# A change to a kernel

A Trainium2 kernel in raw Bass. Each change is traced through the code before it is run; then its result is given, and at the end why.

## The inputs

The reference program's inputs, by name, type and shape:

~~~text
x: float32 [3125, 32]
src: int32 [100000]
dst: int32 [100000]
edge_attr_3: float32 [100000, 3]
L0_gnn_w: float32 [4, 32, 32]
L0_gnn_fc_w: float32 [1, 64]
L0_gnn_fc_b: float32 [1]
L0_gnn_bias: float32 [32]
L1_gnn_Wq: float32 [32, 32]
L1_gnn_Wk: float32 [32, 32]
L1_gnn_Wv: float32 [32, 32]
L1_gnn_Wo: float32 [32, 32]
L2_gnn_W1: float32 [64, 32, 32]
L2_gnn_R1: float32 [32, 32]
L2_gnn_b1: float32 [32]
L2_gnn_g1: float32 [32]
L2_gnn_be1: float32 [32]
L2_gnn_W2: float32 [64, 32, 32]
L2_gnn_R2: float32 [32, 32]
L2_gnn_b2: float32 [32]
L2_gnn_g2: float32 [32]
L2_gnn_be2: float32 [32]
L2_gnn_W3: float32 [64, 32, 32]
L2_gnn_R3: float32 [32, 32]
L2_gnn_b3: float32 [32]
L2_gnn_g3: float32 [32]
L2_gnn_be3: float32 [32]
L3_gnn_Wq: float32 [4, 32, 32]
L3_gnn_Wk: float32 [4, 32, 32]
L3_gnn_Wv: float32 [4, 32, 32]
L3_gnn_Wout: float32 [32, 32]
~~~

## The kernel

This version passes the check below. Parts that the changes do not touch are left out, as marked.

~~~python
import concourse.bass as bass
from concourse import mybir
from contextlib import ExitStack
FP = mybir.dt.float32
BF = mybir.dt.bfloat16
I32 = mybir.dt.int32
U8 = mybir.dt.uint8
ALU = mybir.AluOpType
ACT = mybir.ActivationFunctionType
AX = mybir.AxisListType
P = 128
NODES = 3125
EDGES = 100000
F = 32
H = 4
NT = (NODES + P - 1) // P
LASTN = NODES - (NT - 1) * P
EP = 125
ET = EDGES // EP
EB = 8
SORTS = ET // EB
R = 8
MAXBLOCKS = (EDGES + R * NODES) // R
G = (MAXBLOCKS + P - 1) // P
NB = G * P
RING = 4
DUMMY = NT * P
BIG = 1.0e30
EPS = 1e-5
INV_D8 = 8 ** -0.5
INV_F = F ** -0.5
class Chain:
    def __init__(self, eng, sem):
        self.eng, self.sem, self.n = eng, sem, 0
    def __call__(self, ins):
        ins.then_inc(self.sem, 1)
        self.n += 1
        self.eng.wait_ge(self.sem, self.n)
    def add(self, ins):
        ins.then_inc(self.sem, 1)
        self.n += 1
    def sync(self):
        self.eng.wait_ge(self.sem, self.n)
def build(nc, A, out, D, upto=99):
    ctx = ExitStack()
    with ctx:
        def sb(name, shape, dt=FP):
            return ctx.enter_context(nc.sbuf_tensor(name, shape, dt))
        def sem(name):
            return ctx.enter_context(nc.semaphore(name))
        bank = [ctx.enter_context(nc.psum_tensor(f"bank{i}", [P, 512], FP)) for i in range(8)]
        ident = sb("ident", [P, P])
        identb = sb("identb", [P, P], BF)
        iota_i = sb("iota_i", [P, P], I32)
        iota_b = sb("iota_b", [P, P], BF)
        below = sb("below", [P, P])
        above = sb("above", [P, P])
        ones = sb("ones", [P, P])
        onesb = sb("onesb", [P, 1])
        work = sb("work", [P, 11808])
        pos_ = [0]
        def carve(n, dt=FP, parts=P):
            k = n if dt in (FP, I32) else (n + 1) // 2
            a = work[0:parts, pos_[0]:pos_[0] + k]
            pos_[0] += k
            return a if dt == FP else a.bitcast(dt)
        key_i = [carve(ET, I32, EP) for _ in range(2)]
        key_f = [carve(ET, FP, EP) for _ in range(2)]
        lo_b = [carve(ET, BF, EP) for _ in range(2)]
        hi_b = [carve(ET, BF, EP) for _ in range(2)]
        payload = carve(ET * 4, FP, EP).rearrange("p (t c) -> p t c", c=4)
# ... lines 72 to 75 left out
        def carve2(n, dt=FP, parts=P):
            k = n if dt in (FP, I32) else (n + 1) // 2
            a = conv[0:parts, cpos[0]:cpos[0] + k]
            cpos[0] += k
            return a if dt == FP else a.bitcast(dt)
        ohlo = [[carve2(EB * P, BF, EP).rearrange("p (j c) -> p j c", c=P) for _ in range(2)] for _ in range(2)]
        ohhi = [[carve2(EB * NT, BF, EP).rearrange("p (j c) -> p j c", c=NT) for _ in range(2)] for _ in range(2)]
        ohloT = [carve2(EB * EP).rearrange("p (j c) -> p j c", c=EP) for _ in range(2)]
        base_sb = [carve2(EB * NT).rearrange("p (j c) -> p j c", c=NT) for _ in range(2)]
        junk = carve2(2 * EB * EP, BF, EP).rearrange("p (j c) -> p j c", c=EP)
        keys_st = [sb(f"keys_st{u}", [EP, 2, EB]) for u in range(2)]
        lo_st = [sb(f"lo_st{u}", [EP, 2, EB], BF) for u in range(2)]
        hi_st = [sb(f"hi_st{u}", [EP, 2, EB], BF) for u in range(2)]
        rank_in = sb("rank_in", [EP, 2, EB])
        picked = carve2(2 * EB * NT, FP, EP).rearrange("p (k j) -> p k j", k=2)
        baseline = sb("baseline", [EP, 2, EB])
        pos_st = [sb(f"pos_st{u}", [EP, 2, EB], I32) for u in range(2)]
        pay_st = [sb(f"pay_st{u}", [EP, EB, 4]) for u in range(2)]
        srt_st = [sb(f"srt_st{u}", [EP, EB]) for u in range(2)]
        deg = [sb(f"deg{k}", [P, NT]) for k in range(2)]
        nblk = [sb(f"nblk{k}", [P, NT]) for k in range(2)]
        nblk_i = sb("nblk_i", [P, NT], I32)
        start = [sb(f"start{k}", [P, NT]) for k in range(2)]
        start_i = [sb(f"start_i{k}", [P, NT], I32) for k in range(2)]
        last_i = [sb(f"last_i{k}", [P, NT], I32) for k in range(2)]
        tot = sb("tot", [P, NT])
        zero = sb("zero", [P, 512])
        gate_in = sb("gate_in", [16, 1])
        gate_out = sb("gate_out", [16, 1])
        fill = sb("fill", [P, 1024, 4])
        s_load = sem("s_load"); s_const = sem("s_const"); s_pool = sem("s_pool")
        s_dve = sem("s_dve"); s_gate = sem("s_gate")
        s_fill = sem("s_fill"); s_filled = sem("s_filled"); s_keys = sem("s_keys")
        s_oh = sem("s_oh"); s_hist = sem("s_hist"); s_histall = sem("s_histall")
        s_nblk = sem("s_nblk"); s_prefix = sem("s_prefix"); s_start = sem("s_start")
        s_base0 = sem("s_base0"); s_flag = sem("s_flag")
        s_oh2 = sem("s_oh2"); s_T = sem("s_T"); s_ohT = sem("s_ohT"); s_key = sem("s_key")
        s_cp = [sem(f"s_cp{k}") for k in range(2)]; s_acc = [sem(f"s_acc{k}") for k in range(2)]
        s_look = sem("s_look"); s_rank = sem("s_rank"); s_pick = sem("s_pick"); s_bl = sem("s_bl"); s_pay = sem("s_pay")
        s_pos = sem("s_pos"); s_sc = [sem(f"s_sc{u}") for u in range(2)]
        hist = [bank[0][:, 0:NT], bank[1][:, 0:NT]]
        look = [bank[2][0:EP, k * 256:k * 256 + EB * NT].rearrange("p (j c) -> p j c", c=NT) for k in range(2)]
        keyrow = [[bank[3 + 2 * 0 + (j // 4)][0:EP, (j % 4) * 128:(j % 4) * 128 + EP] for j in range(EB)],
                  [bank[5 + (j // 4)][0:EP, (j % 4) * 128:(j % 4) * 128 + EP] for j in range(EB)]]
        trb = bank[7].bitcast(BF) if hasattr(bank[7], 'bitcast') else bank[7][:, :].bitcast(BF)
        x = sb("x", [P, NT, F])
        h = sb("h", [P, NT, F])
        hT = sb("hT", [F, NT * P])
        wide = sb("wide", [P, NT * P])
        comb = sb("comb", [P, G * 32])
        fill0 = comb[:, 0:1024]
        lnm = sb("lnm", [P, NT])
        lns = sb("lns", [P, NT])
        rcnt = sb("rcnt", [P, NT])
        eps = sb("eps", [P, 1])
        idx_a = sb("idx_a", [P, G + RING, R], I32)
        idx_c = sb("idx_c", [P, G + RING, R], I32)
        valid = sb("valid", [P, G, R])
# ... lines 134 to 180 left out
        bn = sb("bn", [F, 8])
        NW = 26
# ... lines 183 to 202 left out
        CH = [(c, min(4, NT - c)) for c in range(0, NT, 4)]
        NCH = len(CH)
        ATT = {0: 0, 1: 1, 5: 2}
        CONV = {2: 0, 3: 1, 4: 2}
        TABF = {0: 36, 1: 64, 2: F, 3: F, 4: F, 5: F}
        QF = {0: H, 1: F, 5: H * F}
        PF = {0: P, 1: F, 5: P}
        WAYS = {0: 2 * H, 1: 3 * F, 5: H * F}
        tabw = {l: sum(64 if m in ATT else 32 for m in range(l + 1)) for l in range(LAYERS)}
        def per(u):
            return G // 2 + (1 - u)
        def groups(eng, body):
            body(0, 0, 0)
            with eng.Fori(0, (G - 1) // 2) as i:
                body(2 * i + 1, 1, i)
                body(2 * i + 2, 0, i + 1)
        def ring(b):
            return (G - b + RING - 1) // RING
        def quads(eng, body, first=0):
            for g in range(first, 3):
                body(g, g % 2, g, 0)
            assert (G - 3) % RING == 0 and RING == 4
            with eng.Fori(0, (G - 3) // RING) as i:
                body(RING * i + 3, 1, 3, i)
                for b in range(3):
                    body(RING * i + 4 + b, b % 2, b, i + 1)
        def batches(eng, body):
            body(0, 0)
            body(1, 1)
            with eng.Fori(1, SORTS // 2) as i:
                for u in range(2):
                    body(2 * i + u, u)
        block = ctx.enter_context(nc.Block())
        @block.sync
        def _(sp):
# ... lines 238 to 240 left out
            with nc.allow_non_contiguous_dma(reason="single columns of a few small vectors"):
                W = []
# ... lines 243 to 269 left out
            for u in range(2):
                sp.wait_ge(s_sc[u], (SORTS // 2) * 2 * EB * 16)
            sp.wait_ge(s_flag, 2 * NT * 16)
            def load_groups(k):
# ... lines 274 to 289 left out
            def load_loc(k):
                sp.dma_start(loc[:, 0:NB], D[f"loc{k}"].rearrange("(a n) -> a n", a=1).to_broadcast([P, NB])).then_inc(s_samer, 16)
# ... lines 292 to 302 left out
            def blocks_out(l):
                w = PF[l] + H if l in ATT else F
                src = out_st if l in ATT else cout
                def store(g, u, o):
                    sp.wait_ge(s_outst, l * G + g + 1)
                    sp.dma_start(D[f"blk{l}"].rearrange("(g p) c -> g p c", p=P)[bass.ds(g, 1), :, :].rearrange("a p c -> (a p) c"),
                                 src[u][:, 0:w]).then_inc(s_outw[u], 16)
                def fetch(g, u, o):
                    k = 0 if l == 0 else 1
                    n0 = sp.value_load(D[f"first{k}"].rearrange("(a g) -> a g", a=1)[:, bass.ds(g, 1)], min_val=0, max_val=NODES - 1)
                    if not (isinstance(g, int) and g < 2):
                        sp.wait_ge(s_q, ATT[l] * G + g - 1)
                    sp.dma_start(window[u][:, 0:QF[l]], D[f"q{l}"][bass.ds(n0, P), :]).then_inc(s_win[u], 16)
                if l not in ATT:
                    groups(sp, store)
# ... lines 318 to 351 left out
            sp.wait_ge(s_xout, 32)
        @block.gpsimd
        def _(pool):
            c = Chain(pool, s_pool)
            c.add(nc.gpsimd.memset(ident[:, :], 0.0))
            c.add(nc.gpsimd.memset(below[:, :], 1.0))
            c.add(nc.gpsimd.memset(above[:, :], 1.0))
            c.add(nc.gpsimd.memset(ones[:, :], 1.0))
            c(nc.gpsimd.iota(iota_i[:, :], pattern=[[1, P]], base=0, channel_multiplier=0))
            nc.gpsimd.affine_select(out=ident[:, :], in_=ident[:, :], compare_op=ALU.not_equal, fill=1.0, base=0,
                                    pattern=[[-1, P]], channel_multiplier=1).then_inc(s_const, 1)
            nc.gpsimd.affine_select(out=below[:, :], in_=below[:, :], compare_op=ALU.is_gt, fill=0.0, base=0,
                                    pattern=[[-1, P]], channel_multiplier=1).then_inc(s_const, 1)
            nc.gpsimd.affine_select(out=above[:, :], in_=above[:, :], compare_op=ALU.is_gt, fill=0.0, base=0,
                                    pattern=[[1, P]], channel_multiplier=-1).then_inc(s_const, 1)
            nc.gpsimd.memset(gate_in[:, :], 0.0).then_inc(s_const, 1)
            nc.gpsimd.iota(sel_i[:, 0, :].rearrange("p (a b) -> p a b", a=H), pattern=[[1, H], [0, F]], base=0, channel_multiplier=-1).then_inc(s_const, 1)
            nc.gpsimd.iota(sel_i[:, 1, :].rearrange("p (a b) -> p a b", b=R), pattern=[[1, P // R], [0, R]], base=0, channel_multiplier=-1).then_inc(s_const, 1)
            nc.gpsimd.iota(mask_i, pattern=[[1, P // R], [0, 16]], base=0, channel_multiplier=0).then_inc(s_const, 1)
            nc.gpsimd.iota(prt_i[:, :], pattern=[[0, 1]], base=0, channel_multiplier=1).then_inc(s_const, 1)
            pool.wait_ge(s_const, 8)
            gates = [0]
            def gate(*waits):
                pool.wait_ge(s_gate, gates[0])
                for s, v in waits:
                    pool.wait_ge(s, v)
                nc.gpsimd.tensor_tensor(gate_out[:, :], gate_in[:, :], gate_in[:, :], ALU.add).then_inc(s_gate, 1)
                gates[0] = gates[0] + 1
            pool.wait_ge(s_filled, 64)
            pool.wait_ge(s_start, 2)
            for k in range(2):
                for t in range(NT):
                    n = P if t < NT - 1 else LASTN
                    pool.indirect_dma_start(
                        out=D[f"flags{k}"], out_offset=bass.IndirectOffsetOnAxis(ap=start_i[k][0:n, t:t + 1], axis=0),
                        in_=ones[0:n, 0:1], in_offset=None).then_inc(s_flag, 16)
            def scatter(g, u):
                gates[0] = g
                gate((s_pos, g + 1))
                for j in range(EB):
                    pool.indirect_dma_start(
                        out=D["slots1"], out_offset=bass.IndirectOffsetOnAxis(ap=pos_st[u][:, 1, j:j + 1], axis=0),
                        in_=pay_st[u][:, j, :], in_offset=None).then_inc(s_sc[u], 16)
                    pool.indirect_dma_start(
                        out=D["slots0"], out_offset=bass.IndirectOffsetOnAxis(ap=pos_st[u][:, 0, j:j + 1], axis=0),
                        in_=srt_st[u][:, j:j + 1], in_offset=None).then_inc(s_sc[u], 16)
            batches(pool, scatter)
            for l in range(LAYERS):
                def gather(g, u, b, o):
                    gates[0] = SORTS + l * G + g
                    need = [(s_stage, l * (G + RING) + g + 1)]
                    if isinstance(g, int) and g == 0:
                        need.append((s_tabw, tabw[l]))
                    gate(*need)
                    f = TABF[l]
                    for r in range(R):
                        pool.indirect_dma_start(
                            out=rows[b][:, r * f:(r + 1) * f], out_offset=None, in_=D[f"tab{l}"],
                            in_offset=bass.IndirectOffsetOnAxis(ap=idx_st[b][:, r:r + 1], axis=0)).then_inc(s_rows[b], 16)
                quads(pool, gather)
                pool.wait_ge(s_outw[0], 16 * (G // 2 + 1) * (l + 1))
                pool.wait_ge(s_outw[1], 16 * (G // 2) * (l + 1))
                if l == 1:
                    pool.wait_ge(s_slread, 1)
                w = PF[l] + H if l in ATT else F
                for t in range(NT):
                    pool.indirect_dma_start(
                        out=comb[:, t * w:(t + 1) * w], out_offset=None, in_=D[f"blk{l}"],
                        in_offset=bass.IndirectOffsetOnAxis(ap=last_i[0 if l == 0 else 1][:, t:t + 1], axis=0)).then_inc(s_comb, 16)
        @block.vector
        def _(dve):
            c = Chain(dve, s_dve)
            v = nc.vector
            v.memset(fill[:, :, 1:4], 0.0).then_inc(s_fill, 1)
# ... lines 426 to 429 left out
            c.add(v.tensor_copy(identb[:, :], ident[:, :]))
            c.add(v.tensor_copy(iota_b[:, :], iota_i[:, :]))
            c(v.memset(onesb[:, :], 1.0))
            v.memset(x[:, NT - 1, :], 0.0).then_inc(s_xpad, 1)
            c.add(v.memset(eps[:, :], EPS))
            c.add(v.memset(idx_a[:, G:, :], 0))
            c(v.memset(idx_c[:, G:, :], 0))
            c.add(v.tensor_single_scalar(sel[:, :, :], sel_i[:, :, :], 0.0, op=ALU.is_equal))
            c(v.tensor_copy(part_f[:, :], prt_i[:, :]))
            c(v.tensor_single_scalar(prt_i[:, :], prt_i[:, :], R.bit_length() - 1, op=ALU.arith_shift_right))
            c(v.tensor_copy(prt_f[:, :], prt_i[:, :]))
            c(v.tensor_scalar(mask[:, :, :], mask_i, prt_f[:, 0:1], None, ALU.is_equal))
            dve.wait_ge(s_w, 16 * NW)
            for i in range(2):
                c(v.tensor_tensor(wtmp[:, :, :], w0[:, :, :], fcw[:, i:i + 1, :].to_broadcast([F, H, F]), ALU.mult))
                c(v.tensor_reduce(wa[:, i * H:(i + 1) * H], wtmp[:, :, :], AX.X, ALU.add))
            for i in range(3):
                v.transpose(w3T[:, i, :], w3[:, i, :]).then_inc(s_wT, 1)
            dve.wait_ge(s_load, 48)
            for k in range(2):
                c.add(v.tensor_copy(key_f[k], key_i[k]))
                c(v.tensor_single_scalar(tmp_i, key_i[k], 127, op=ALU.bitwise_and))
                c(v.tensor_copy(lo_b[k], tmp_i))
                c(v.tensor_single_scalar(tmp_i, key_i[k], 7, op=ALU.arith_shift_right))
                c(v.tensor_copy(hi_b[k], tmp_i))
            c.add(v.tensor_copy(payload[:, :, 0], key_f[0]))
            c(v.tensor_copy(payload[:, :, 1:4], attr.rearrange("p (t c) -> p t c", c=3)))
            def onehots(g, u, done):
                for k in range(2):
                    v.tensor_tensor(ohlo[k][u], iota_b[0:EP, None, :].to_broadcast([EP, EB, P]),
                                    lo_b[k][:, bass.ds(g * EB, EB)].unsqueeze(2).to_broadcast([EP, EB, P]),
                                    ALU.is_equal).then_inc(done, 1)
                    v.tensor_tensor(ohhi[k][u], iota_b[0:EP, None, 0:NT].to_broadcast([EP, EB, NT]),
                                    hi_b[k][:, bass.ds(g * EB, EB)].unsqueeze(2).to_broadcast([EP, EB, NT]),
                                    ALU.is_equal).then_inc(done, 1)
            def count(g, u):
                if not (isinstance(g, int) and g < 2):
                    dve.wait_ge(s_hist, g - 1)
                onehots(g, u, s_oh)
            batches(dve, count)
            dve.wait_ge(s_histall, 2)
            for k in range(2):
                c(v.tensor_copy(deg[k][:, :], hist[k]))
                c(v.tensor_scalar(tot[:, :], deg[k][:, :], 1.0, float(R - 1), ALU.max, ALU.add))
                c(v.tensor_copy(nblk_i[:, :], tot[:, :]))
                c(v.tensor_single_scalar(nblk_i[:, :], nblk_i[:, :], R.bit_length() - 1, op=ALU.arith_shift_right))
                c(v.tensor_copy(nblk[k][:, :], nblk_i[:, :]))
                v.sem_inc(s_nblk, 1) if False else v.tensor_copy(tot[:, :], nblk[k][:, :]).then_inc(s_nblk, 1)
                dve.wait_ge(s_prefix, k + 1)
                c(v.tensor_copy(tot[:, :], bank[3][:, NT:2 * NT]))
                c(v.tensor_tensor_scan(start[k][:, :], ones[:, 0:NT], tot[:, :], 0.0, ALU.mult, ALU.add))
                c(v.tensor_tensor(start[k][:, :], start[k][:, :], tot[:, :], ALU.subtract))
                c(v.tensor_tensor(start[k][:, :], start[k][:, :], bank[3][:, 0:NT], ALU.add))
                c(v.tensor_tensor(tot[:, :], start[k][:, :], nblk[k][:, :], ALU.add))
                c(v.tensor_scalar(tot[:, :], tot[:, :], -1.0, None, ALU.add))
                c(v.tensor_copy(last_i[k][:, :], tot[:, :]))
                c(v.tensor_copy(start_i[k][:, :], start[k][:, :]))
                v.tensor_scalar(start[k][:, :], start[k][:, :], float(R), None, ALU.mult).then_inc(s_start, 1)
            dve.wait_ge(s_start, 2)
            def columns(g, u):
                onehots(g, u, s_oh2)
                for k in range(2):
                    v.tensor_copy(lo_st[u][:, k, :], lo_b[k][:, bass.ds(g * EB, EB)]).then_inc(s_oh2, 1)
                    v.tensor_scalar(hi_st[u][:, k, :], hi_b[k][:, bass.ds(g * EB, EB)], 128.0, None, ALU.mult).then_inc(s_oh2, 1)
                    v.tensor_copy(keys_st[u][:, k, :], key_f[k][:, bass.ds(g * EB, EB)]).then_inc(s_oh2, 1)
            def positions(g, u):
                dve.wait_ge(s_key, g + 1)
                for k in range(2):
                    for j in range(EB):
                        v.scalar_tensor_tensor(junk[:, k * EB + j, :], keyrow[k][j], keys_st[u][:, k, j:j + 1],
                                               below[0:EP, 0:EP], ALU.is_equal, ALU.mult,
                                               accum_out=rank_in[:, k, j:j + 1]).then_inc(s_rank, 1)
                dve.wait_ge(s_look, 2 * g + 2)
# ... lines 503 to 506 left out
                v.tensor_reduce(baseline[:, :, :].rearrange("p k j -> p (k j)"),
                                picked[:, :, :].rearrange("p k (j c) -> p (k j) c", c=NT), AX.X, ALU.add).then_inc(s_bl, 1)
                if not (isinstance(g, int) and g < 2):
                    dve.wait_ge(s_sc[u], (g - u) * (EB * 16))
                v.tensor_copy(pay_st[u][:, :, :], payload[:, bass.ds(g * EB, EB), :]).then_inc(s_pay, 1)
                v.tensor_copy(srt_st[u][:, :], key_f[1][:, bass.ds(g * EB, EB)]).then_inc(s_pay, 1)
                dve.wait_ge(s_pay, 2 * g + 2)
                dve.wait_ge(s_bl, g + 1)
# ... lines 515 to 519 left out
            positions(0, 0)
            with dve.Fori(1, SORTS // 2) as i:
                columns(2 * i, 0)
                positions(2 * i - 1, 1)
                columns(2 * i + 1, 1)
                positions(2 * i, 0)
            positions(SORTS - 1, 1)
            dve.wait_ge(s_wp, 1)
            c.add(v.tensor_scalar(wqk[:, :], bank[3][0:F, 0:P], INV_F, None, ALU.mult))
# ... lines 529 to 534 left out
            def prepare(k):
# ... lines 536 to 538 left out
                v.tensor_scalar(same_g[:, :], flg[:, :], -1.0, 1.0, ALU.mult, ALU.add).then_inc(s_same, 1)
                v.tensor_scalar(loc_g[:, :], cum[:, :], cum[:, 0:1], None, ALU.subtract).then_inc(s_same, 1)
                dve.wait_ge(s_off, k + 1)
                v.tensor_scalar(first_i[:, :], cum[:, 0:1], bank[3][0:G, 0:1], -1.0, ALU.add, ALU.add).then_inc(s_nid, 1)
# ... lines 543 to 605 left out
            def stage(l, g, b):
                src = idx_a if l in ATT else idx_c
                v.tensor_copy(idx_st[b][:, :], src[:, bass.ds(g, 1), :].rearrange("p a c -> p (a c)")).then_inc(s_stage, 1)
            def place(g, u):
                v.tensor_scalar(spread_q[u][:, :], loc[:, bass.ds(g * P, P)], part_f[:, 0:1], None, ALU.is_equal).then_inc(s_E, 1)
            def attention(l):
                a, f, q, pf = ATT[l], TABF[l], QF[l], PF[l]
# ... lines 613 to 624 left out
                def slots(ap):
                    return ap.rearrange("p a r -> p (a r)").unsqueeze(2).to_broadcast([P, R, H])
                def products(g, u, b, o):
                    n = a * G + g + 1
                    X = rows[b][:, 0:R * f].rearrange("p (r c) -> p r c", c=f)
                    Q = bank[4 + u][:, 0:q]
# ... lines 631 to 634 left out
                    if l == 0:
                        v.tensor_tensor(dif[:, :, :], X[:, :, F:F + H], Q.unsqueeze(1).to_broadcast([P, R, H]), ALU.add).then_inc(s_prod, 1)
                    elif l == 1:
                        v.tensor_tensor(prod[:, 0:R * F].rearrange("p (r c) -> p r c", c=F), X[:, :, 0:F],
                                        Q.unsqueeze(1).to_broadcast([P, R, F]), ALU.mult).then_inc(s_prod, 1)
                    else:
                        v.tensor_tensor(prod[:, :].rearrange("p (r h c) -> p r h c", h=H, c=F), X.unsqueeze(2).to_broadcast([P, R, H, F]),
                                        Q.rearrange("p (h c) -> p h c", h=H).unsqueeze(1).to_broadcast([P, R, H, F]), ALU.mult).then_inc(s_prod, 1)
                def scores(g):
                    dve.wait_ge(s_prod, a * G + g + 1)
                    if l == 0:
                        v.scalar_tensor_tensor(sc_[:, :, :], dif[:, :, :], 0.2, dif[:, :, :], ALU.mult, ALU.max).then_inc(s_raw, 1)
                    else:
                        m = R * F if l == 1 else R * H * F
                        v.tensor_reduce(sc_[:, :, :].rearrange("p r h -> p (r h)"),
                                        prod[:, 0:m].rearrange("p (a c) -> p a c", a=R * H), AX.X, ALU.add).then_inc(s_raw, 1)
                def penalty(g):
                    dve.wait_ge(s_raw, a * G + g + 1)
                    v.tensor_tensor(sc_[:, :, :], sc_[:, :, :], slots(pen[:, bass.ds(g, 1), :]), ALU.add).then_inc(s_scored, 1)
                def block_max(g):
                    n = a * G + g + 1
                    dve.wait_ge(s_scored, n)
                    if not (isinstance(g, int) and g == 0 and a == 0):
                        dve.wait_ge(s_partT, n - 1)
                    v.tensor_reduce(stat[:, H:2 * H], sc_[:, :, :].rearrange("p r h -> p h r"), AX.X, ALU.max).then_inc(s_bmax, 1)
                def less_max(g):
                    dve.wait_ge(s_bmax, a * G + g + 1)
                    v.tensor_tensor(dif[:, :, :], sc_[:, :, :], stat[:, H:2 * H].unsqueeze(1).to_broadcast([P, R, H]), ALU.subtract).then_inc(s_dif, 1)
                def filled(g):
                    dve.wait_ge(s_exp, a * G + g + 1)
                    v.tensor_tensor(ex[:, :, :], ex[:, :, :], slots(valid[:, bass.ds(g, 1), :]), ALU.mult).then_inc(s_ev, 1)
                def block_den(g):
                    dve.wait_ge(s_ev, a * G + g + 1)
                    v.tensor_reduce(stat[:, 0:H], ex[:, :, :].rearrange("p r h -> p h r"), AX.X, ALU.add).then_inc(s_den, 1)
                def weighted(g, b):
                    X = rows[b][:, 0:R * f].rearrange("p (r c) -> p r c", c=f)
                    if l == 1:
                        v.tensor_tensor(prod[:, 0:R * F].rearrange("p (r h c) -> p r h c", h=H, c=F // H),
                                        X[:, :, F:2 * F].rearrange("p r (h c) -> p r h c", h=H),
                                        ex[:, :, :].unsqueeze(3).to_broadcast([P, R, H, F // H]), ALU.mult).then_inc(s_wv, 1)
                    else:
                        v.tensor_tensor(prod[:, :].rearrange("p (r h c) -> p r h c", h=H, c=F), X[:, :, 0:F].unsqueeze(2).to_broadcast([P, R, H, F]),
                                        ex[:, :, :].unsqueeze(3).to_broadcast([P, R, H, F]), ALU.mult).then_inc(s_wv, 1)
                def block_sums(g, b):
                    dve.wait_ge(s_wv, a * G + g + 1)
                    v.tensor_reduce(part[:, 0:pf], prod[:, 0:R * pf].rearrange("p (r c) -> p c r", c=pf), AX.X, ALU.add).then_inc(s_part, 1)
                    stage(l, g + RING, b)
                def carry_in(g):
                    v.tensor_scalar(penr[:, :], same[0:H, bass.ds(g * P, P)], -1.0, BIG, ALU.add, ALU.mult).then_inc(s_penr, 1)
                    v.tensor_copy(runmax[:, 0:1], runmax[:, P:P + 1]).then_inc(s_carry, 1)
                def carry_max(g):
                    n = a * G + g + 1
                    dve.wait_ge(s_penr, n)
                    dve.wait_ge(s_carry, n)
                    dve.wait_ge(s_partT, n)
                    v.tensor_tensor_scan(runmax[:, 1:P + 1], penr[:, :], bank[1][0:H, P:2 * P], runmax[:, 0:1], ALU.add, ALU.max).then_inc(s_runmax, 1)
                def carry_diff(g):
                    dve.wait_ge(s_runmax, a * G + g + 1)
                    v.tensor_tensor(dd[:, 0, :], bank[1][0:H, P:2 * P], runmax[:, 1:P + 1], ALU.subtract).then_inc(s_dd, 1)
                    v.tensor_tensor(dd[:, 1, :], runmax[:, 0:P], runmax[:, 1:P + 1], ALU.subtract).then_inc(s_dd, 1)
                def carry_clip(g):
                    n = a * G + g + 1
                    dve.wait_ge(s_dd, 3 * n - 1)
                    if not (isinstance(g, int) and g == 0 and a == 0):
                        dve.wait_ge(s_numS, n - 1)
                        dve.wait_ge(s_denS, n - 1)
                    v.tensor_scalar(dd[:, 1, :], dd[:, 1, :], 0.0, None, ALU.min).then_inc(s_dd, 1)
                def carry_same(g):
                    dve.wait_ge(s_ww, a * G + g + 1)
                    v.tensor_tensor(ww[:, 1, :], ww[:, 1, :], same[0:H, bass.ds(g * P, P)], ALU.mult).then_inc(s_w0, 1)
                def carry_den1(g):
                    dve.wait_ge(s_w0, a * G + g + 1)
                    v.tensor_tensor(den1[:, :], bank[1][0:H, 0:P], ww[:, 0, :], ALU.mult).then_inc(s_den1, 1)
                def carry_den(g, u):
                    dve.wait_ge(s_den1, a * G + g + 1)
                    v.tensor_tensor_scan(denS[u][:, :], ww[:, 1, :], den1[:, :], denS[1 - u][:, P - 1:P], ALU.mult, ALU.add).then_inc(s_denS, 1)
                def carry_num1(g):
                    dve.wait_ge(s_wE, a * G + g + 1)
                    v.tensor_tensor(num1[0:pf, :], bank[0][0:pf, 0:P], wE[0:pf, 0:P], ALU.mult).then_inc(s_num1, 1)
                def carry_num(g, u):
                    dve.wait_ge(s_num1, a * G + g + 1)
                    v.tensor_tensor_scan(numS[u][0:pf, :], wE[0:pf, P:2 * P], num1[0:pf, :], numS[1 - u][0:pf, P - 1:P], ALU.mult, ALU.add).then_inc(s_numS, 1)
                def body(g, u, b, o):
                    carry_in(g - 1)
                    products(g, u, b, o)
                    scores(g)
                    carry_max(g - 1)
                    penalty(g)
                    carry_diff(g - 1)
                    block_max(g)
                    carry_clip(g - 1)
                    less_max(g)
                    place(g + 2, u)
                    filled(g)
                    carry_same(g - 1)
                    block_den(g)
                    carry_den1(g - 1)
                    weighted(g, b)
                    carry_den(g - 1, 1 - u)
                    block_sums(g, b)
                    carry_num1(g - 1)
                    carry_num(g - 1, 1 - u)
# ... lines 737 to 778 left out
            def convolution(l):
# ... lines 780 to 784 left out
                def body(g, u, b, o):
                    n = q * G + g + 1
                    X = rows[b][:, 0:R * F].rearrange("p (j c) -> p j c", c=F)
                    hat = hats[:, bass.ds(g * R, R), :, :]
                    if not (isinstance(g, int) and g < 2 and q == 0):
                        dve.wait_ge(s_tb, n - 2)
                    v.tensor_tensor(b12[:, :, :].rearrange("p j (b a) -> p j b a", b=4),
                                    hat[:, :, 2, :].unsqueeze(3).to_broadcast([P, R, 4, 4]),
                                    hat[:, :, 1, :].unsqueeze(2).to_broadcast([P, R, 4, 4]), ALU.mult).then_inc(s_b12, 1)
                    dve.wait_ge(s_b12, n)
                    v.tensor_tensor(m12[u].rearrange("p j (b k) -> p j b k", k=16), b12[:, :, :].unsqueeze(2).to_broadcast([P, R, P // R, 16]),
                                    mask[:, :, :].unsqueeze(1).to_broadcast([P, R, P // R, 16]), ALU.mult).then_inc(s_m12, 1)
                    dve.wait_ge(s_rows[b], (o + (l * ring(b) + 1)) * (R * 16))
                    v.tensor_tensor(xb[u], X.unsqueeze(2).to_broadcast([P, R, 4, F]),
                                    hat[:, :, 0, :].unsqueeze(3).to_broadcast([P, R, 4, F]), ALU.mult).then_inc(s_xb, 1)
                    dve.wait_ge(s_xb, n)
                    stage(l, g + RING, b)
                    if not (isinstance(g, int) and g < 2):
                        scan(g - 2, u)
                def scan(g, u):
                    n = q * G + g + 1
                    dve.wait_ge(s_msg, n)
                    if isinstance(g, int) and g == 0:
                        dve.wait_ge(s_m12, n)
                    else:
                        dve.wait_ge(s_agg, n - 1)
                    v.tensor_tensor_scan(aggS[u][:, :], same[:, bass.ds(g * P, P)], bank[2][0:F, 0:P],
                                         aggS[1 - u][:, P - 1:P], ALU.mult, ALU.add).then_inc(s_agg, 1)
                quads(dve, body)
                scan(G - 2, (G - 2) % 2)
                scan(G - 1, (G - 1) % 2)
            def conv_nodes(l):
                q = CONV[l]
                y = wide[0:F, 0:NT * P]
                dve.wait_ge(s_comb, 16 * NT * (l + 1))
                cm = comb[:, 0:NT * F].rearrange("p (t c) -> p t c", c=F)
                v.tensor_tensor(cm, cm, rcnt[:, :].unsqueeze(2).to_broadcast([P, NT, F]), ALU.mult).then_inc(s_yn, 1)
                dve.wait_ge(s_yc, NCH * (q + 1))
                if q < 2:
                    c(v.scalar_tensor_tensor(y, y, 0.01, y, ALU.mult, ALU.max))
                c(v.tensor_tensor(y, y, hT[:, :], ALU.add))
                mu, var, scale = bn[:, 0:1], bn[:, 1:2], bn[:, 2:3]
                c(v.tensor_reduce(mu, y[:, 0:NODES], AX.X, ALU.add))
                c(v.tensor_scalar(mu, mu, 1.0 / NODES, None, ALU.mult))
                c(v.tensor_scalar(y, y, mu, None, ALU.subtract))
                c(v.tensor_tensor(ytmp[:, :], y, y, ALU.mult))
                c(v.tensor_reduce(var, ytmp[:, 0:NODES], AX.X, ALU.add))
                v.tensor_scalar(var, var, 1.0 / NODES, None, ALU.mult).then_inc(s_bnv, 1)
                dve.wait_ge(s_bns, q + 1)
                c(v.reciprocal(scale, var))
                c(v.tensor_tensor(scale, scale, cb[:, 3 * q + 1:3 * q + 2], ALU.mult))
                v.tensor_scalar(hT[:, :], y, scale, cb[:, 3 * q + 2:3 * q + 3], ALU.mult, ALU.add).then_inc(s_xT, 1)
                for i, (t, m) in enumerate(((0, 16), (16, NT - 16))):
                    dve.wait_ge(s_xTp, 2 * q + i + 1)
                    c(v.tensor_copy(h[:, t:t + m, :], bank[6 + i][:, 0:m * F].rearrange("p (t c) -> p t c", c=F)))
                if q < 2:
                    v.memset(bn[:, 4:5], 0.0).then_inc(s_tabr, 1)
                else:
                    v.tensor_tensor(x[:, :, :], x[:, :, :], h[:, :, :], ALU.add).then_inc(s_done, 1)
                    dve.wait_ge(s_done, done_of[l])
            for l in range(LAYERS):
                if l < 2:
                    prepare(l)
                if l in (0, 1, 2, 5):
                    layernorm((0, 1, 2, 5).index(l))
                if l == 2:
                    v.memset(bn[:, 4:5], 0.0).then_inc(s_tabr, 1)
                if l in ATT:
                    node_tables(l)
                    attention(l)
                    attention_nodes(l)
                else:
                    convolution(l)
                    conv_nodes(l)
        @block.tensor
        def _(pe):
            mm = nc.tensor.matmul
            pe.wait_ge(s_fill, 4)
            for k in range(2):
                mm(hist[k], zero[:, 0:P], zero[:, 0:NT], start=True, stop=False)
            def count(g, u):
                pe.wait_ge(s_oh, 4 * g + 4)
                for k in range(2):
                    for j in range(EB):
                        last = mm(hist[k], ohlo[k][u][:, j, :], ohhi[k][u][:, j, :], start=False, stop=False)
                last.then_inc(s_hist, 1)
            batches(pe, count)
            for k in range(2):
                mm(hist[k], zero[:, 0:P], zero[:, 0:NT], start=False, stop=True).then_inc(s_histall, 1)
            for k in range(2):
                pe.wait_ge(s_nblk, k + 1)
                if k:
                    pe.wait_ge(s_start, k)
                mm(bank[3][:, 0:NT], above[:, :], nblk[k][:, :], start=True, stop=True)
                mm(bank[3][:, NT:2 * NT], ones[:, :], nblk[k][:, :], start=True, stop=True).then_inc(s_prefix, 1)
            pe.wait_ge(s_start, 2)
            for k in range(2):
                mm(hist[k], ident[:, :], start[k][:, :], start=True, stop=True).then_inc(s_acc[k], 1)
            def rank(g, u):
                first = isinstance(g, int) and g == 0
                pe.wait_ge(s_oh2, 10 * g + 10)
                for k in range(2):
                    if k or not first:
                        pe.wait_ge(s_ohT, 2 * g + k)
                    for j in range(EB):
                        last = nc.tensor.transpose(trb[:, j * P:j * P + EP], ohlo[k][u][:, j, :], identb[0:EP, 0:EP])
                    last.then_inc(s_T, 1)
                for j in range(EB):
                    for k in range(2):
                        pe.wait_ge(s_cp[k], EB * g + j + 1)
                        mm(hist[k], ohlo[k][u][:, j, :], ohhi[k][u][:, j, :], start=False, stop=True,
                           skip_group_check=True).then_inc(s_acc[k], 1)
                if not first:
                    pe.wait_ge(s_pick, 2 * g)
                for k in range(2):
                    pe.wait_ge(s_ohT, 2 * g + k + 1)
                    for j in range(EB):
                        last = mm(look[k][:, j, :], ohloT[k][:, j, :], base_sb[k][:, j, :], start=True, stop=True)
                    last.then_inc(s_look, 1)
                if not first:
                    pe.wait_ge(s_rank, 16 * g)
                for k in range(2):
                    for j in range(EB):
                        lo = lo_st[u][:, k, j:j + 1].to_broadcast([EP, EP])
                        hi = hi_st[u][:, k, j:j + 1].to_broadcast([EP, EP])
                        mm(keyrow[k][j], lo, identb[0:EP, 0:EP], start=True, stop=False)
                        last = mm(keyrow[k][j], hi, identb[0:EP, 0:EP], start=False, stop=True)
                last.then_inc(s_key, 1)
            batches(pe, rank)
            tr = nc.tensor.transpose
            def bank_ours(i):
                mm(bank[i][0:F, 0:1], zero[:, 0:F], zero[:, 0:1], start=True, stop=True)
            pe.wait_ge(s_wT, 3)
            pe.wait_ge(s_rank, 16 * SORTS)
            for hh in range(H):
                one = slice(hh * F, (hh + 1) * F)
# ... lines 921 to 935 left out
            def h_transposed(n):
                pe.wait_ge(s_h, n + 1)
                for i, (t, m) in enumerate(CH):
                    if i >= 2:
                        pe.wait_ge(s_hTc, NCH * n + i - 1)
                    for k in range(m):
                        last = tr(bank[4 + i % 2][0:F, k * P:(k + 1) * P], h[:, t + k, :], ident[:, :])
                    last.then_inc(s_hTp, 1)
            def node_tables(l):
                a, w = ATT[l], WAYS[l]
                wt = {0: wa, 1: wkvq, 5: wqk}[l]
                pe.wait_ge(s_hTc, NCH * ((0, 1, 2, 5).index(l) + 1))
                for i, (t, m) in enumerate(CH):
                    if i >= 2:
                        pe.wait_ge(s_tc, 2 * NCH * a + 2 * (i - 1))
                    for k in range(m):
                        last = mm(bank[6 + i % 2][:, k * w:(k + 1) * w], hT[:, (t + k) * P:(t + k + 1) * P], wt[:, :], start=True, stop=True)
                    last.then_inc(s_tp, 1)
            def attention(l):
                a, pf = ATT[l], PF[l]
                def query(g, u, o):
                    pe.wait_ge(s_win[u], 16 * (a * per(u) + o + 1))
                    pe.wait_ge(s_E, a * (G + 2) + g + 1)
                    mm(bank[4 + u][:, 0:QF[l]], spread_q[u][:, :], window[u][:, 0:QF[l]], start=True, stop=True).then_inc(s_q, 1)
                def inward(g):
                    n = a * G + g + 1
                    pe.wait_ge(s_den, n)
                    pe.wait_ge(s_part, n)
                    tr(bank[0][0:pf, 0:P], part[:, 0:pf], ident[:, :])
                    tr(bank[1][0:H, 0:P], stat[:, 0:H], ident[:, :])
                    tr(bank[1][0:H, P:2 * P], stat[:, H:2 * H], ident[:, :]).then_inc(s_partT, 1)
# ... lines 967 to 979 left out
                def body(g, u):
                    outward(g - 1, 1 - u)
                    inward(g)
# ... lines 983 to 1001 left out
                def products(i):
                    t, m = CH[i]
                    pe.wait_ge(s_aTc, NCH * a + i + 1)
                    for k in range(m):
                        n = t + k
                        last = mm(bank[6 + n // 16][:, (n % 16) * F:(n % 16 + 1) * F], aT[i % 2][0:pf, k * P:(k + 1) * P], wt[:, :], start=True, stop=True)
                    return last
# ... lines 1009 to 1015 left out
            def convolution(l):
                q = CONV[l]
                pe.wait_ge(s_cw, 16 * (q + 1))
                def outer(g, u):
                    n = q * G + g + 1
                    pe.wait_ge(s_m12, n)
                    pe.wait_ge(s_xb, n)
                    if not (isinstance(g, int) and g == 0):
                        pe.wait_ge(s_tsb, n - 1)
                    for j in range(R):
                        last = mm(bank[4 + j // 2][:, (j % 2) * 2 * P:(j % 2 + 1) * 2 * P], xb[u][:, j, :, :].rearrange("p k c -> p (k c)"),
                                  m12[u][:, j, :], start=True, stop=True)
                    last.then_inc(s_tb, 1)
                def weights(g, u):
                    n = q * G + g + 1
                    pe.wait_ge(s_tsb, n)
                    if not (isinstance(g, int) and g == 0):
                        pe.wait_ge(s_agg, n - 1)
                    for k in range(16):
                        last = mm(bank[2][0:F, 0:P], cw[:, k, :], tsb[u][:, k, :], start=(k == 0), stop=(k == 15))
                    last.then_inc(s_msg, 1)
                def back(g, u):
                    n = q * G + g + 1
                    pe.wait_ge(s_agg, n)
                    if not (isinstance(g, int) and g == 0):
                        pe.wait_ge(s_outst, l * G + g)
                    bank_ours(3)
                    tr(bank[3][:, 0:F], aggS[u][:, :], ident[0:F, 0:F]).then_inc(s_back, 1)
                def body(g, u, o):
                    outer(g, u)
                    if not (isinstance(g, int) and g == 0):
                        weights(g - 1, 1 - u)
                        if not (isinstance(g, int) and g == 1):
                            back(g - 2, u)
                body(0, 0, 0)
# ... lines 1051 to 1058 left out
            def conv_nodes(l):
                q = CONV[l]
                cm = comb[:, 0:NT * F].rearrange("p (t c) -> p t c", c=F)
                pe.wait_ge(s_yn, q + 1)
                for i, (t, m) in enumerate(CH):
                    if i >= 2:
                        pe.wait_ge(s_yc, NCH * q + i - 1)
                    last = mm(bank[4 + i % 2][0:F, 0:m * P], cr[:, q, :], hT[:, t * P:(t + m) * P], start=True, stop=False)
                    for k in range(m):
                        last = mm(bank[4 + i % 2][0:F, k * P:(k + 1) * P], cm[:, t + k, :], ident[:, :], start=False, stop=(k == m - 1))
                    last.then_inc(s_y, 1)
                pe.wait_ge(s_xT, q + 1)
                for i, (t, m) in enumerate(((0, 16), (16, NT - 16))):
                    for k in range(m):
                        last = tr(bank[6 + i][:, k * F:(k + 1) * F], hT[:, (t + k) * P:(t + k + 1) * P], ident[0:F, 0:F])
                    last.then_inc(s_xTp, 1)
                if q < 2:
                    nc.tensor.nop().then_inc(s_cwuse, 1) if False else None
            for l in range(LAYERS):
                if l < 2:
                    prepare(l)
                if l in (0, 1, 2, 5):
                    h_transposed((0, 1, 2, 5).index(l))
                if l in ATT:
                    node_tables(l)
                    attention(l)
                    attention_nodes(l)
                else:
                    convolution(l)
                    conv_nodes(l)
        @block.scalar
        def _(act):
            def rank(g, u):
                first = isinstance(g, int) and g == 0
                if not first:
                    act.wait_ge(s_look, 2 * g)
                for k in range(2):
                    act.wait_ge(s_T, 2 * g + k + 1)
                    nc.scalar.activation(ohloT[k], trb[:, :].rearrange("p (j c) -> p j c", c=P)[:, :, 0:EP],
                                         ACT.Copy).then_inc(s_ohT, 1)
                for j in range(EB):
                    for k in range(2):
                        act.wait_ge(s_acc[k], EB * g + j + 1)
                        nc.scalar.activation(base_sb[k][:, j, :], hist[k], ACT.Copy).then_inc(s_cp[k], 1)
            batches(act, rank)
            cp = nc.scalar.activation
            def layernorm(n):
                act.wait_ge(s_var, n + 1)
                cp(lns[:, :], lns[:, :], ACT.Sqrt, bias=eps[:, 0:1]).then_inc(s_std, 1)
            def attention(l):
                a, pf = ATT[l], PF[l]
                def exps(g):
                    n = a * G + g + 1
                    act.wait_ge(s_dif, n)
                    cp(ex[:, :, :], dif[:, :, :], ACT.Exp).then_inc(s_exp, 1)
                def carries(g):
                    n = a * G + g + 1
                    act.wait_ge(s_dd, 3 * n)
                    cp(ww[:, :, :], dd[:, :, :], ACT.Exp).then_inc(s_ww, 1)
                def spread(g):
                    n = a * G + g + 1
                    act.wait_ge(s_wx, n)
                    cp(wE[0:pf, :], bank[2][0:pf, 0:2 * P], ACT.Copy).then_inc(s_wE, 1)
                def outs(g, u, o):
                    act.wait_ge(s_back, l * G + g + 1)
                    if not (isinstance(g, int) and g < 2):
                        act.wait_ge(s_outw[u], 16 * (per(u) * l + o))
                    elif l:
                        act.wait_ge(s_outw[u], 16 * per(u) * l)
                    cp(out_st[u][:, 0:pf + H], bank[3][:, 0:pf + H], ACT.Copy).then_inc(s_outst, 1)
                def body(g, u, o):
                    exps(g)
                    carries(g - 1)
                    outs(g - 2, u, o - 1)
                    spread(g - 1)
# ... lines 1134 to 1138 left out
                body(3, 1, 1)
                with act.Fori(2, (G - 1) // 2) as i:
                    body(2 * i, 0, i)
                    body(2 * i + 1, 1, i)
# ... lines 1143 to 1147 left out
            def attention_nodes(l):
                a, pf = ATT[l], PF[l]
                for i, (t, m) in enumerate(CH):
                    act.wait_ge(s_aT, NCH * a + i + 1)
                    cp(aT[i % 2][0:pf, 0:m * P], bank[4 + i % 2][0:pf, 0:m * P], ACT.Copy).then_inc(s_aTc, 1)
            def convolution(l):
                q = CONV[l]
                def body(g, u, o):
                    n = q * G + g + 1
                    act.wait_ge(s_tb, n)
                    if not (isinstance(g, int) and g < 2):
                        act.wait_ge(s_msg, n - 2)
                    view = tsb[u].rearrange("p k n -> p n k")
                    for b in range(4):
                        last = cp(view[:, 32 * b:32 * b + 32, :], bank[4 + b][:, :].rearrange("p (n k) -> p n k", k=16), ACT.Copy)
                    last.then_inc(s_tsb, 1)
                    if not (isinstance(g, int) and g < 2):
                        outs(g - 2, u, o - 1)
                def outs(g, u, o):
                    act.wait_ge(s_back, l * G + g + 1)
                    if isinstance(g, int) and g < 2:
                        act.wait_ge(s_outw[u], 16 * per(u) * l)
                    else:
                        act.wait_ge(s_outw[u], 16 * (per(u) * l + o))
                    cp(cout[u][:, :], bank[3][:, 0:F], ACT.Copy).then_inc(s_outst, 1)
                body(0, 0, 0)
# ... lines 1174 to 1182 left out
            def conv_nodes(l):
                q = CONV[l]
                for i, (t, m) in enumerate(CH):
                    act.wait_ge(s_y, NCH * q + i + 1)
                    cp(wide[0:F, t * P:(t + m) * P], bank[4 + i % 2][0:F, 0:m * P], ACT.Identity,
                       bias=cb[:, 3 * q:3 * q + 1]).then_inc(s_yc, 1)
                act.wait_ge(s_bnv, q + 1)
                cp(bn[:, 1:2], bn[:, 1:2], ACT.Sqrt, bias=eps[0:F, 0:1]).then_inc(s_bns, 1)
            for l in range(LAYERS):
                if l in (0, 1, 2, 5):
# ... lines 1193 to 1199 left out
LAYERS = 6
_NAMES = ["x", "src", "dst", "edge_attr_3"]
_SCRATCH = {
# ... lines 1203 to 1208 left out
def kernel(**inputs):
# ... lines 1210 to 1214 left out
    for n, v in inputs.items():
        a = np.ascontiguousarray(v)
        arrays["in_" + n] = a
        A[n] = nc.dram_tensor("in_" + n, a.shape, mybir.dt.from_np(a.dtype), kind="ExternalInput").ap()
    D = {n: nc.dram_tensor("d_" + n, s, FP, kind="Internal").ap() for n, s in _SCRATCH.items()}
    for k in range(2):
        D[f"same{k}"] = nc.dram_tensor(f"d_same{k}", (NB,), U8, kind="Internal").ap()
        D[f"loc{k}"] = nc.dram_tensor(f"d_loc{k}", (NB,), U8, kind="Internal").ap()
        D[f"first{k}"] = nc.dram_tensor(f"d_first{k}", (G,), I32, kind="Internal").ap()
    o = nc.dram_tensor("out", (NODES, F), FP, kind="ExternalOutput").ap()
# ... lines 1225 to 1227 left out
~~~

## The check

Each version is built for the chip and then run in the instruction-level simulator with its race detector on. The run must end, and the outputs must be finite and agree with the reference within bounds. A version can fail by a data race, a semaphore race, a deadlock, NaN or inf, wrong values, a read of memory that it has not written, or a refusal by the build. The simulator fills memory that was never written with NaN and refuses most reads of bytes that still belong to an earlier tile.

## Change 1, to the kernel above

~~~diff
--- before.py
+++ after.py
@@ -106,7 +106,7 @@
         s_load = sem("s_load"); s_const = sem("s_const"); s_pool = sem("s_pool")
         s_dve = sem("s_dve"); s_gate = sem("s_gate")
         s_fill = sem("s_fill"); s_filled = sem("s_filled"); s_keys = sem("s_keys")
-        s_oh = sem("s_oh"); s_hist = sem("s_hist"); s_histall = sem("s_histall")
+        s_oh = sem("s_oh"); s_ohp = sem("s_ohp"); s_lo = sem("s_lo"); s_hist = sem("s_hist"); s_histall = sem("s_histall")
         s_nblk = sem("s_nblk"); s_prefix = sem("s_prefix"); s_start = sem("s_start")
         s_base0 = sem("s_base0"); s_flag = sem("s_flag")
         s_oh2 = sem("s_oh2"); s_T = sem("s_T"); s_ohT = sem("s_ohT"); s_key = sem("s_key")
@@ -377,6 +377,16 @@
                     pool.wait_ge(s, v)
                 nc.gpsimd.tensor_tensor(gate_out[:, :], gate_in[:, :], gate_in[:, :], ALU.add).then_inc(s_gate, 1)
                 gates[0] = gates[0] + 1
+            def count(g, u):
+                gates[0] = g
+                if isinstance(g, int) and g < 2:
+                    gate((s_lo, 1))
+                else:
+                    gate((s_hist, g - 1))
+                nc.gpsimd.tensor_tensor(ohlo[1][u], iota_b[0:EP, None, :].to_broadcast([EP, EB, P]),
+                                        lo_b[1][:, bass.ds(g * EB, EB)].unsqueeze(2).to_broadcast([EP, EB, P]),
+                                        ALU.is_equal).then_inc(s_ohp, 1)
+            batches(pool, count)
             pool.wait_ge(s_filled, 64)
             pool.wait_ge(s_start, 2)
             for k in range(2):
@@ -386,7 +396,7 @@
                         out=D[f"flags{k}"], out_offset=bass.IndirectOffsetOnAxis(ap=start_i[k][0:n, t:t + 1], axis=0),
                         in_=ones[0:n, 0:1], in_offset=None).then_inc(s_flag, 16)
             def scatter(g, u):
-                gates[0] = g
+                gates[0] = SORTS + g
                 gate((s_pos, g + 1))
                 for j in range(EB):
                     pool.indirect_dma_start(
@@ -398,7 +408,7 @@
             batches(pool, scatter)
             for l in range(LAYERS):
                 def gather(g, u, b, o):
-                    gates[0] = SORTS + l * G + g
+                    gates[0] = 2 * SORTS + l * G + g
                     need = [(s_stage, l * (G + RING) + g + 1)]
                     if isinstance(g, int) and g == 0:
                         need.append((s_tabw, tabw[l]))
@@ -452,20 +462,22 @@
                 c(v.tensor_copy(lo_b[k], tmp_i))
                 c(v.tensor_single_scalar(tmp_i, key_i[k], 7, op=ALU.arith_shift_right))
                 c(v.tensor_copy(hi_b[k], tmp_i))
+            v.memset(bn[:, 5:6], 0.0).then_inc(s_lo, 1)
             c.add(v.tensor_copy(payload[:, :, 0], key_f[0]))
             c(v.tensor_copy(payload[:, :, 1:4], attr.rearrange("p (t c) -> p t c", c=3)))
-            def onehots(g, u, done):
+            def onehots(g, u, done, wide_keys=(0, 1)):
                 for k in range(2):
-                    v.tensor_tensor(ohlo[k][u], iota_b[0:EP, None, :].to_broadcast([EP, EB, P]),
-                                    lo_b[k][:, bass.ds(g * EB, EB)].unsqueeze(2).to_broadcast([EP, EB, P]),
-                                    ALU.is_equal).then_inc(done, 1)
+                    if k in wide_keys:
+                        v.tensor_tensor(ohlo[k][u], iota_b[0:EP, None, :].to_broadcast([EP, EB, P]),
+                                        lo_b[k][:, bass.ds(g * EB, EB)].unsqueeze(2).to_broadcast([EP, EB, P]),
+                                        ALU.is_equal).then_inc(done, 1)
                     v.tensor_tensor(ohhi[k][u], iota_b[0:EP, None, 0:NT].to_broadcast([EP, EB, NT]),
                                     hi_b[k][:, bass.ds(g * EB, EB)].unsqueeze(2).to_broadcast([EP, EB, NT]),
                                     ALU.is_equal).then_inc(done, 1)
             def count(g, u):
                 if not (isinstance(g, int) and g < 2):
                     dve.wait_ge(s_hist, g - 1)
-                onehots(g, u, s_oh)
+                onehots(g, u, s_oh, (0,))
             batches(dve, count)
             dve.wait_ge(s_histall, 2)
             for k in range(2):
@@ -863,7 +875,8 @@
             for k in range(2):
                 mm(hist[k], zero[:, 0:P], zero[:, 0:NT], start=True, stop=False)
             def count(g, u):
-                pe.wait_ge(s_oh, 4 * g + 4)
+                pe.wait_ge(s_oh, 3 * g + 3)
+                pe.wait_ge(s_ohp, g + 1)
                 for k in range(2):
                     for j in range(EB):
                         last = mm(hist[k], ohlo[k][u][:, j, :], ohhi[k][u][:, j, :], start=False, stop=False)
~~~

### Trace

1. The diff, hunk by hunk.
 - Semaphores `s_ohp` and `s_lo` are added.
 - Pool gains `count(g, u)`: a gate, then an is_equal `tensor_tensor` into `ohlo[1][u]` that increments `s_ohp`. It is run by `batches` before the waits on `s_filled` and `s_start`.
 - The gate base in `scatter` becomes `SORTS + g`; in `gather` it becomes `2 * SORTS + l * G + g`.
 - DVE adds a memset of `bn[:, 5:6]` that increments `s_lo`.
 - `onehots` gains `wide_keys`; DVE's `count` passes `(0,)`.
 - PE's `count` waits `s_oh` at `3 * g + 3` and `s_ohp` at `g + 1`.

2. Gate numbering. `ET = 800`, `EB = 8`, so `SORTS = 100`. `gate` waits `s_gate >= gates[0]`, then increments `s_gate` once. Count 0 waits for 0, count 1 for 1; in the loop, i = 1 gives g = 2 and 3, i = 25 gives 50 and 51, i = 49 gives 98 and 99. After them `s_gate` is 100. Scatter 0 waits for 100 and scatter 99 for 199. Gather l = 0, g = 0 waits for 200. With `G = 123` (15625 blocks over 128), layer 1 starts at 323, which is 200 plus 123 gathers. Every Pool line between the block header and the vector block is printed, and no other call of `gate` stands there. The numbering is exact, and each gate also orders the rewrite of `gate_out` behind the previous one.

3. PE's thresholds. DVE's `count` with `(0,)` issues `ohlo[0]`, `ohhi[0]`, `ohhi[1]`: three increments a batch. For g = 0, 1, 50, 99 PE waits for 3, 6, 153, 300, and DVE's totals after those batches are 3, 6, 153, 300. Pool's totals are 1, 2, 51, 100 against `g + 1`. `columns` uses the default `(0, 1)`, so it gives 4 + 6 = 10, which matches `s_oh2` at `10 * g + 10`.

4. Does Pool read `lo_b[1]` and `iota_b` before they are written? Counts 0 and 1 wait `s_lo >= 1`. The memset raising it is issued after `c(v.tensor_copy(hi_b[k], tmp_i))` for k = 1, whose Chain call waits `s_dve` at the running total. `lo_b[1]` was written under an earlier `c(...)`. `iota_b` went out through `c.add`, and the `c(v.memset(onesb...))` just after it waits for a total that includes it. Thus all these writes have completed when `s_lo` rises. Counts from 2 on do not wait for `s_lo`, but Pool's own wait stream already passed it.

5. Does Pool overwrite `ohlo[1][u]` while PE still reads it? Batch 2 uses u = 0 and waits `s_hist >= 1`; that increment sits on the last matmul of PE's batch 0. Matmuls complete in program order, as the Trainium skill says in its TensorE page, so the increment covers all 16 reads. Batch 3 waits for 2 and uses u = 1; batch 99 waits for 98, that is batch 97, also u = 1. Slots and values agree.

6. Two Pool writes in flight: batches 0 and 1 go to different u, hence different carved ranges. A Pool instruction may start on one core while another core finishes the previous one, but here no Pool count reads what a Pool instruction wrote, apart from the gate, which reads `gate_in`, whose memset was covered by `pool.wait_ge(s_const, 8)`. `s_ohp` has a single incrementing engine and each PE wait asks for the whole total issued through batch g, so one batch cannot stand in for another. The skill describes GpSimd's queue as strict FIFO, and completion as all eight cores being done.

7. Later reuse of `ohlo[1][u]` by DVE in `columns`. DVE passes `s_histall >= 2` first; PE issues those matmuls after waiting `s_ohp >= 100` and after every counting matmul. The chain Pool write, `s_ohp`, PE, `s_histall`, DVE orders the second writer. DVE's batches still keep its own reuse behind `s_hist`.

8. Does anything DVE does after `s_lo` clash with Pool's first writes? The payload copies read `key_f[0]` and `attr` while Pool may write `ohlo[1][0]`. `attr` and `conv` are defined in left-out lines. The printed carves in `work` come to 1600 + 1600 + 800 + 800 + 3200 = 8000 of 11808 words, leaving 3808. The `carve2` buffers need 2048 + 400 + 2000 + 400 + 1000 + 400 = 6248, so `conv` cannot be the remaining tail of `work`. `attr` needs 2400 words and fits in that tail. No printed line overlaps `attr` with `ohlo`; nothing further can be said from what is shown.

9. Could the move deadlock? Pool now counts before waiting `s_filled` and `s_start`. `s_lo` needs DVE past `s_w` and `s_load`; those come from SP's loads, and SP's first printed dependence on Pool's scatters and flags, `s_sc` and `s_flag`, comes after them. `s_const` has already been supplied by Pool. PE's batch 0 needs DVE's three and Pool's one; Pool's batch 2 needs PE's batch 0. Then `s_histall` leads to `s_start`, and Pool reaches its flags afterwards. The graph runs forward. SP's left-out early lines are not guessed at.

10. Legality of the new operands. All three are SBUF bf16 on 125 partitions starting at partition 0, with repeats in free dimensions only; no PSUM is touched. The instruction is an elementwise two-input op on GpSimd, which the skill lists as slow but valid. The skill does not say whether is_equal is accepted there for bf16; this is the remaining doubt at build. Values are exact: integers 0 to 127 in bf16 and a result of 0 or 1. Contention with DVE for the shared ports delays one side and changes no data.

11. `bn` is `[F, 8]`, so column 5 exists. Printed uses touch columns 0, 1, 2 and 4. Since DVE is the only printed writer of column 5 and nobody printed reads it, the marker store does not disturb results. Two more semaphores against the 256 on the core, of which some are reserved: the names visible come to something over a hundred.

12. Weighing. Gate bases, thresholds and slot reuse all agree at the first, middle and last trips. The riskiest new access is Pool's write of `ohlo[1][u]` against PE's reads of the batch two before; `gate((s_hist, g - 1))` closes it, and `pe.wait_ge(s_ohp, g + 1)` closes the other direction. What is left is acceptance of the compare on GpSimd. The forecast is a pass.

Verdict before the run: it passes the check (chance of passing: 85 in 100).

### Result

The version was refused by the build.

~~~text
AssertionError: tensor_tensor on nc.gpsimd: is_equal with in0 dt.bfloat16, in1 dt.bfloat16 and out dt.bfloat16 has no Pool-engine datapath: with a floating-point out the Pool engine runs only pow, or add, subtract and mult on floating-point inputs (neuron-cc: NCC_IBIR766 "the Pool engine only supports pow/add/subtract/mult for float TensorTensor", or NCC_IXCG966 / NCC_IXCG083 when in0 is a 32- or 64-bit integer); use nc.vector.tensor_tensor
  line 353, in build: @block.gpsimd
  line 389, in _: batches(pool, count)
  line 230, in batches: body(0, 0)
  line 386, in count: nc.gpsimd.tensor_tensor(ohlo[1][u], iota_b[0:EP, None, :].to_broadcast([EP, EB, P]),
~~~

## Trying a fix

The message refuses the `nc.gpsimd.tensor_tensor` at line 386, reached from `batches(pool, count)` through `body(0, 0)`. Its inputs, `iota_b` and `lo_b[1]`, and its output `ohlo[1][u]` are bf16, and the op is `ALU.is_equal`. With a floating-point output that Pool form takes only pow, add, subtract and mult. The change set this off by carrying DVE's compare over unchanged; step 10 left exactly that doubt open. Following the message's `nc.vector` advice would undo the move. The repair needs an accepted two-tensor op and a compare in another form: subtract into `ohlo[1][u]`, wait for completion, then compare in place with the immediate 0.0. Differences from -127 to 127 are exact in bf16. The other printed Pool `tensor_tensor`, in `gate`, already uses add.

~~~diff
--- before.py
+++ after.py
@@ -107,5 +107,5 @@
         s_dve = sem("s_dve"); s_gate = sem("s_gate")
         s_fill = sem("s_fill"); s_filled = sem("s_filled"); s_keys = sem("s_keys")
-        s_oh = sem("s_oh"); s_ohp = sem("s_ohp"); s_lo = sem("s_lo"); s_hist = sem("s_hist"); s_histall = sem("s_histall")
+        s_oh = sem("s_oh"); s_ohp = sem("s_ohp"); s_ohd = sem("s_ohd"); s_lo = sem("s_lo"); s_hist = sem("s_hist"); s_histall = sem("s_histall")
         s_nblk = sem("s_nblk"); s_prefix = sem("s_prefix"); s_start = sem("s_start")
         s_base0 = sem("s_base0"); s_flag = sem("s_flag")
@@ -386,5 +386,7 @@
                 nc.gpsimd.tensor_tensor(ohlo[1][u], iota_b[0:EP, None, :].to_broadcast([EP, EB, P]),
                                         lo_b[1][:, bass.ds(g * EB, EB)].unsqueeze(2).to_broadcast([EP, EB, P]),
-                                        ALU.is_equal).then_inc(s_ohp, 1)
+                                        ALU.subtract).then_inc(s_ohd, 1)
+                pool.wait_ge(s_ohd, g + 1)
+                nc.gpsimd.tensor_single_scalar(ohlo[1][u], ohlo[1][u], 0.0, op=ALU.is_equal).then_inc(s_ohp, 1)
             batches(pool, count)
             pool.wait_ge(s_filled, 64)
~~~

The subtract is on the message's accepted list, and `s_ohd` at `g + 1` completes it before the in-place compare. `s_ohp` still rises once a batch, after the compare, so PE's `g + 1` holds; gate bases stay unchanged. The reuse gate now covers both writes. The main risk is whether Pool accepts a bf16 compare with an immediate. A lesser risk is an overlap of `attr` with `ohlo` in left-out lines. One semaphore is added. A pass is more likely than not. Chance of passing: 76 in 100.

The patched version passed the check.

The run confirms that the build accepts the bf16 subtract and a Pool compare with the immediate 0.0, and that the outputs still agree with the reference within bounds; the patched version was not run on a chip. The patch cures the fault and keeps the one-hot of `ohlo[1]` on Pool. The wait on `s_ohd` orders the compare after the subtract whose result it reads; both start at partition 0, so each core reads only partitions that it wrote itself, and the run does not show whether the wait could be left out. It gives up the single-instruction form. The printed code shows no other place to mend.

## Why change 1 failed

The rule that decides the case comes from the message: the Pool engine's form of `tensor_tensor` with a floating-point output has only a few arithmetic ops, and a compare is not among them. No semaphore value or schedule enters into it, because the assertion is raised while the program is being built. Before the change the vector engine ran this compare, so the rule never applied to it.

On a chip. The build refuses this version, so no program exists and nothing reaches a chip.

The trace in hindsight. Step 10 went wrong. It called the instruction "an elementwise two-input op on GpSimd, which the skill lists as slow but valid". The Trainium skill's GPSIMD page gives `tensor_tensor` add as its example, so validity was carried over from one ALU op to another. The step did name the open point, acceptance of is_equal for bf16, but step 12 forecast a pass without closing it.

The printed code held a warning, though no proof. Before the change, Pool's only `tensor_tensor`, in `gate`, uses `ALU.add`, and its comparisons go through `affine_select`, a different instruction. Every printed is_equal `tensor_tensor` stood on `nc.vector`. The op, the bf16 operands and the engine were all printed, so the builder's Pool rule would have settled it before the run. The patched version shows that the bar is on the form, not on every compare: Pool's `tensor_single_scalar` with is_equal on bf16 is accepted.

The counts of steps 2, 3 and 8 hold on a recount: 100 sorts, 123 groups, three `s_oh` increments a batch, 8000 and 6248 words. They could not bear on a refusal at build.

To carry over. When a `tensor_tensor` moves from the Vector engine to Pool, check its ALU op together with the input and output dtypes: with a floating-point output the build accepts only pow, or add, subtract and mult on floating-point inputs, so a bf16 is_equal is refused.
